# A change to a kernel

A Trainium2 kernel in raw Bass. Each change is traced through the code before it is run; then its result is given, and at the end why.

## The inputs

From the reference program:

~~~python
kernel_name = 'mk_xattn_seq_d2_seqx_r4_78b9ad'
~~~

The reference program's inputs, by name, type and shape:

~~~text
x: float32 [16, 128, 512]
ctx_2048: float32 [16, 128, 512]
L0_xattn_ln1_w: float32 [512]
L0_xattn_ln1_b: float32 [512]
L0_xattn_ln2_w: float32 [512]
L0_xattn_ln2_b: float32 [512]
L0_xattn_maa_x: float32 [512]
L0_xattn_maa_w1: float32 [512, 160]
L0_xattn_maa_w2: float32 [5, 32, 512]
L0_xattn_maa_stack: float32 [5, 512]
L0_xattn_time_decay: float32 [512]
L0_xattn_decay_w1: float32 [512, 64]
L0_xattn_decay_w2: float32 [64, 512]
L0_xattn_faaaa: float32 [32, 16]
L0_xattn_Wr: float32 [512, 512]
L0_xattn_Wk: float32 [512, 512]
L0_xattn_Wv: float32 [512, 512]
L0_xattn_Wg: float32 [512, 512]
L0_xattn_Wo: float32 [512, 512]
L0_xattn_gn_w: float32 [512]
L0_xattn_gn_b: float32 [512]
L0_xattn_ffn_maa_k: float32 [512]
L0_xattn_ffn_maa_r: float32 [512]
L0_xattn_ffn_Wk: float32 [512, 512]
L0_xattn_ffn_Wr: float32 [512, 512]
L0_xattn_ffn_Wv: float32 [512, 512]
L1_xattn_ln1_scale: float32 [512]
L1_xattn_ln1_offset: float32 [512]
L1_xattn_wq1: float32 [512, 2048]
L1_xattn_bq1: float32 [2048]
L1_xattn_wk1: float32 [512, 2048]
L1_xattn_bk1: float32 [2048]
L1_xattn_wv1: float32 [512, 2048]
L1_xattn_bv1: float32 [2048]
L1_xattn_wo1: float32 [2048, 512]
L1_xattn_bo1: float32 [512]
L1_xattn_bias_k1: float32 [1, 1, 16, 128]
L1_xattn_bias_v1: float32 [1, 1, 16, 128]
L1_xattn_ln2_scale: float32 [512]
L1_xattn_ln2_offset: float32 [512]
L1_xattn_wq2: float32 [512, 2048]
L1_xattn_bq2: float32 [2048]
L1_xattn_wk2: float32 [512, 2048]
L1_xattn_bk2: float32 [2048]
L1_xattn_wv2: float32 [512, 2048]
L1_xattn_bv2: float32 [2048]
L1_xattn_wo2: float32 [2048, 512]
L1_xattn_bo2: float32 [512]
L1_xattn_bias_k2: float32 [1, 1, 16, 128]
L1_xattn_bias_v2: float32 [1, 1, 16, 128]
L1_xattn_ln_mlp_scale: float32 [512]
L1_xattn_ln_mlp_offset: float32 [512]
L1_xattn_w_fc1: float32 [512, 2048]
L1_xattn_b_fc1: float32 [2048]
L1_xattn_w_fc2: float32 [2048, 512]
L1_xattn_b_fc2: float32 [512]
~~~

## The kernel

This version passes the check below. Parts that the changes do not touch are left out, as marked.

~~~python
from contextlib import ExitStack
import numpy as np
import concourse.bass as bass
from concourse import mybir
ALU = mybir.AluOpType
ACT = mybir.ActivationFunctionType
AX = mybir.AxisListType.X
F32 = mybir.dt.float32
FR = mybir.dt.float32r
P = 128
B, L, E = 16, 128, 512
EC = E // P
NQ = B // 4
QT = 4 * L
# ... lines 15 to 20 left out
VEC_NAMES = ["ln1_w", "ln1_b", "ln2_w", "ln2_b", "maa_x", "stack0", "stack1", "stack2", "stack3", "stack4",
             "time_decay", "faaaa", "gn_w", "gn_b", "ffn_maa_k", "ffn_maa_r",
             "s1", "o1", "s2", "o2", "s3", "o3"]
VEC = {n: i * EC for i, n in enumerate(VEC_NAMES)}
NV = len(VEC_NAMES) * EC
class Steps:
    def __init__(self, engine, sem, base=0):
        self.engine, self.sem, self.base, self.n = engine, sem, base, 0
    def link(self, instruction):
        self.n += 1
        instruction.then_inc(self.sem, 1)
        self.engine.wait_ge(self.sem, self.base + self.n)
def mm3(pe, out, lhs, rhs, first, last):
    pe.matmul(out, lhs[0], rhs[0], start=first, stop=False)
    pe.matmul(out, lhs[0], rhs[1], start=False, stop=False)
    return pe.matmul(out, lhs[1], rhs[0], start=False, stop=last)
# ... lines 37 to 42 left out
        ins = v.bn_aggr(mv[:, b, :], stats[:, b, :])
    ins.then_inc(stats_ready, 1)
def layernorm_dve(v, x4, xn4, stats, mv, std, rstd, bn_done, stats_ready, std_ready, xn0_ready, n, link):
    layernorm_stats(v, x4, stats, mv, rstd, bn_done, stats_ready, n)
    v.wait_ge(std_ready, n + 1)
    link(v.reciprocal(rstd[:, :], std[:, :]))
    for b in range(4):
        v.tensor_scalar(xn4[:, b, :], x4[:, b, :], mv[:, b, 0:1], rstd[:, b:b + 1], ALU.subtract,
                        ALU.mult).then_inc(xn0_ready, 1)
def time_mix(nc, io, x2):
# ... lines 53 to 55 left out
    with ExitStack() as ctx:
        def sb(n, s, d=F32):
            return ctx.enter_context(nc.sbuf_tensor("tm_" + n, s, d))
        def ps(n, s):
            return ctx.enter_context(nc.psum_tensor("tm_" + n, s, F32))
        def sem(n):
            return ctx.enter_context(nc.semaphore("tm_" + n))
        vec = sb("vec", [P, NV])
        ident = sb("ident", [P, P])
# ... lines 65 to 79 left out
        xq = sb("xq", [P, 4, E])
        stats = sb("stats", [P, 4, 6])
        mv = sb("mv", [P, 4, 2])
        std = sb("std", [P, 4])
        rstd = sb("rstd", [P, 4])
        s0 = sb("s0", [P, EC, HS, 4])
        xn = sb("xn", [P, EC, 4, L + 1])
        sx = sb("sx", [P, EC, QT])
        xf = sb("xf", [P, EC, QT])
        x_hi = sb("x_hi", [P, EC, QT], FR)
        x_lo = sb("x_lo", [P, EC, QT], FR)
# ... lines 91 to 102 left out
        const_in, small_in = sem("const_in"), sem("small_in")
        w_in, w_hi_ready, w_ready = [sem("w_in0"), sem("w_in1")], sem("w_hi_ready"), sem("w_ready")
        x_in, s0_in, res_in, x2_out, quad_done = sem("x_in"), sem("s0_in"), sem("res_in"), sem("x2_out"), sem("quad_done")
        bn_done = sem("bn_done")
        stats_ready, std_ready, xn0_ready = sem("stats_ready"), sem("std_ready"), sem("xn0_ready")
        xnT_full, xn_ready, prev_ready = sem("xnT_full"), sem("xn_ready"), sem("prev_ready")
        xf_ready, hi_ready, split_ready, x_used = sem("xf_ready"), sem("hi_ready"), sem("split_ready"), sem("x_used")
# ... lines 110 to 112 left out
        dve_step, v_hi_ready, v_split_ready = sem("dve_step"), sem("v_hi_ready"), sem("v_split_ready")
# ... lines 114 to 119 left out
        ready = sem("ready")
# ... lines 121 to 124 left out
        raw = [rr, gg]
# ... lines 126 to 128 left out
        DVE_STEPS = 1 + 4 + 8 + 3
# ... lines 130 to 145 left out
        def _(sp):
# ... lines 147 to 153 left out
            sp.dma_start(xq[:], io["x"][0:4].rearrange("b t e -> t b e")).then_inc(x_in, 16)
            for j in range(5):
                if j >= 2:
                    sp.wait_ge(w_ready, 2 + j - 1)
                sp.dma_start(raw[j % 2][:], io["l0w"][j]).then_inc(w_in[j % 2], 16)
            def quad(q, last):
                if not isinstance(q, int) or q > 0:
                    sp.wait_ge(scanned, q * (2 * HALVES))
                sp.dma_start(s0[:], io["s0"][bass.ds(q, 1)].rearrange("a p c d b -> (a p) c d b")).then_inc(s0_in, 16)
                if not last:
                    sp.wait_ge(xn0_ready, q * 4 + 4)
                    sp.dma_start(xq[:], io["x"][bass.ds(q * 4 + 4, 4)].rearrange("b t e -> t b e")).then_inc(x_in, 16)
                sp.wait_ge(acc_full, q * 4 + 4)
                sp.dma_start(sx[:], io["x"][bass.ds(q * 4, 4)].rearrange("b t e -> t b e")).then_inc(res_in, 16)
                sp.wait_ge(quad_done, q + 1)
                sp.dma_start(x2[bass.ds(q * 4, 4)].rearrange("b t e -> t b e"), sx[:]).then_inc(x2_out, 16)
# ... lines 170 to 173 left out
            sp.wait_ge(x2_out, NQ * 16 + 16)
        @block.gpsimd
        def _(gp):
            gp.memset(eps[:], EPS).then_inc(ready, 1)
            gp.memset(wd[:], 0.0).then_inc(ready, 1)
            gp.memset(kk[:, :, :, 0:1], 1.0).then_inc(ready, 1)
            gp.memset(vv[:, :, :, 0:1], 0.0).then_inc(ready, 1)
            gp.memset(h5e[0:1, 0:1], 0.0).then_inc(x2_out, 16)
            with gp.Fori(0, NQ) as q:
                for t in range(HALVES):
                    if t >= 4:
                        gp.wait_ge(rs_used, q * HALVES + (t - 3))
                    gp.wait_ge(scanned, q * (2 * HALVES) + 2 * (t + 1))
                    g = t // 8
                    gp.tensor_tensor(prod[t % 4], state[t % 2], rr[:, g:g + 1, :].broadcast_to([P, 2, QT]), ALU.mult).then_inc(rs_ready, 1)
        @block.scalar
        def _(act):
            act.wait_ge(small_in, 48)
            act.activation(spread_v[:].rearrange("p a b -> p (a b)"), raw_spread, ACT.Copy).then_inc(w_hi_ready, 1)
            act.activation(lora1[0][:], raw_lora1, ACT.Copy).then_inc(w_hi_ready, 1)
            act.activation(dec1[0][:], raw_dec1, ACT.Copy).then_inc(w_hi_ready, 1)
            for j in range(5):
                act.wait_ge(w_in[j % 2], 16 * (j // 2 + 1))
                act.activation(w_hi[:, j], raw[j % 2][:], ACT.Copy).then_inc(w_hi_ready, 1)
            act.wait_ge(ready, 4)
            act.wait_ge(const_in, N_CONST)
            act.wait_ge(w_ready, 7)
            with act.Fori(0, NQ) as q:
                def hi(j, c):
                    act.wait_ge(xf_ready, q * (4 * J) + (4 * j + c + 1))
                    if j > 0:
                        x_used_wait(act, q, j - 1, c)
                    act.activation(x_hi[:, c, :], xf[:, c, :], ACT.Copy).then_inc(hi_ready, 1)
                def decay(f):
# ... lines 208 to 211 left out
                    act.activation(ew[:], pj[(3 + f) % 2][:], ACT.Exp, bias=vec[:, col:col + 1]).then_inc(pj_free, 1)
                    act.wait_ge(pj_free, q * 7 + (3 + f + 1))
                    act.activation(wd[:, f, :, 1:L], quad3(ew[:])[:, :, 0:L - 1], ACT.Exp, scale=-1.0).then_inc(ew_ready, 1)
                def evacuate(j):
                    for f in range(EC):
# ... lines 217 to 219 left out
                        elif j == 3:
                            ins = act.activation(kk[:, f, :, 1:L + 1], quad3(vb[:, f, :]), ACT.Copy)
                        elif j == 4:
                            ins = act.activation(vv[:, f, :, 1:L + 1], quad3(vb[:, f, :]), ACT.Copy)
# ... lines 224 to 226 left out
                act.wait_ge(stats_ready, q + 1)
                act.activation(std[:, :], mv[:, :, 1], ACT.Sqrt, bias=eps[:]).then_inc(std_ready, 1)
                for c in range(EC):
                    act.wait_ge(xnT_full, q * 4 + (c + 1))
                    act.activation(xn[:, c, :, 1:L + 1], quad3(vb[:, c, :]), ACT.Identity,
                                   bias=vec[:, VEC["ln1_b"] + c:VEC["ln1_b"] + c + 1],
                                   scale=vec[:, VEC["ln1_w"] + c:VEC["ln1_w"] + c + 1]).then_inc(xn_ready, 1)
# ... lines 234 to 257 left out
                for c in range(EC):
                    act.activation(quad3(x_hi[:, c, :]), vv[:, c, :, 0:L], ACT.Copy).then_inc(v_hi_ready, 1)
                act.wait_ge(s0_in, q * 16 + 16)
                for t in range(HALVES):
                    act.wait_ge(vb_full, q * HALVES + (t + 1))
                    d = 2 * (t % 8)
                    act.activation(vb[:, 2 * (t % 2):2 * (t % 2) + 2, 0:QT:L], s0[:, t // 8, d:d + 2, :], ACT.Copy).then_inc(s0_set, 1)
                for c in range(EC):
                    act.wait_ge(cent_ready, q * 4 + (c + 1))
                    act.activation(quad3(xf[:, c, :]), vv[:, c, :, 1:L + 1], ACT.Square).then_inc(sq_ready, 1)
                act.wait_ge(var_full, q + 1)
                act.activation(ew[:], mx[0][:], ACT.Sqrt, bias=eps[:]).then_inc(gstd_ready, 1)
                for c in range(EC):
                    act.wait_ge(y_ready, q * 4 + (c + 1))
                    act.activation(x_hi[:, c, :], xf[:, c, :], ACT.Copy).then_inc(y_hi_ready, 1)
        @block.vector
        def _(v):
            v.wait_ge(w_hi_ready, 3)
            v.tensor_tensor(lora1[1][:], raw_lora1, lora1[0][:], ALU.subtract).then_inc(w_ready, 1)
            v.tensor_tensor(dec1[1][:], raw_dec1, dec1[0][:], ALU.subtract).then_inc(w_ready, 1)
            for j in range(5):
                v.wait_ge(w_hi_ready, 3 + j + 1)
                v.tensor_tensor(w_lo[:, j], raw[j % 2][:], w_hi[:, j], ALU.subtract).then_inc(w_ready, 1)
            v.wait_ge(ready, 4)
            v.wait_ge(const_in, N_CONST)
            v.wait_ge(w_ready, 7)
            with v.Fori(0, NQ) as q:
                steps = Steps(v, dve_step, q * DVE_STEPS)
                link = steps.link
                v.wait_ge(x_in, q * 16 + 16)
                layernorm_dve(v, xq, xf, stats, mv, std, rstd, bn_done, stats_ready, std_ready, xn0_ready, q, link)
                v.tensor_copy(xn[:, :, :, 0], prev[:, :, bass.ds(q * 4, 4)]).then_inc(prev_ready, 1)
                v.wait_ge(prev_ready, q + 1)
                v.wait_ge(x2_out, q * 16 + 16)
                for c in range(EC):
                    v.wait_ge(xn_ready, q * 4 + (c + 1))
                    link(v.tensor_tensor(quad3(sx[:, c, :]), xn[:, c, :, 0:L], xn[:, c, :, 1:L + 1], ALU.subtract))
                    if c == 0:
                        v.wait_ge(xnT_full, q * 4 + 4)
                    m = VEC["maa_x"] + c
                    v.scalar_tensor_tensor(out=quad3(xf[:, c, :]), in0=quad3(sx[:, c, :]), scalar=vec[:, m:m + 1],
                                           in1=xn[:, c, :, 1:L + 1], op0=ALU.mult, op1=ALU.add).then_inc(xf_ready, 1)
                def lo(j, c):
                    v.wait_ge(hi_ready, q * (4 * J) + (4 * j + c + 1))
                    v.tensor_tensor(x_lo[:, c, :], xf[:, c, :], x_hi[:, c, :], ALU.subtract).then_inc(split_ready, 1)
                for c in range(EC):
                    lo(0, c)
                for j in range(1, J):
                    for c in range(EC):
                        s = VEC["stack%d" % MIX[j]] + c
                        n = (j - 1) * 4 + c
                        v.wait_ge(split_ready, q * (4 * J) + (4 * (j - 1) + c + 1))
                        v.wait_ge(mx_full, q * 20 + (n + 1))
                        v.scalar_tensor_tensor(out=xf[:, c, :], in0=mx[n % 2][:], scalar=vec[:, s:s + 1],
                                               in1=sx[:, c, :], op0=ALU.add, op1=ALU.mult).then_inc(mx_free, 1)
# ... lines 313 to 315 left out
                        v.tensor_tensor(quad3(xf[:, c, :]), quad3(xf[:, c, :]), xn[:, c, :, 1:L + 1], ALU.add).then_inc(xf_ready, 1)
                    lo(j, EC - 1)
                v.wait_ge(f_free, q * 16 + 8)
                for c in range(EC):
                    u = VEC["faaaa"] + c
                    v.scalar_tensor_tensor(out=quad3(sx[:, c, :]), in0=quad3(rr[:, c, :]), scalar=vec[:, u:u + 1],
                                           in1=kk[:, c, :, 1:L + 1], op0=ALU.mult, op1=ALU.mult).then_inc(ruk_ready, 1)
                for c in range(EC):
                    v.wait_ge(v_hi_ready, q * 4 + (c + 1))
                    v.tensor_tensor(quad3(x_lo[:, c, :]), vv[:, c, :, 0:L], quad3(x_hi[:, c, :]), ALU.subtract).then_inc(v_split_ready, 1)
                v.wait_ge(v_split_ready, q * 4 + 4)
                for c in range(EC):
                    v.wait_ge(bonus_full, q * 4 + (c + 1))
                    v.tensor_tensor(vv[:, c, :, 1:L + 1], quad3(pj[c % 2][:]), vv[:, c, :, 1:L + 1], ALU.mult).then_inc(bonus_used, 1)
                v.wait_ge(bonus_used, q * 4 + 4)
                def add_bonus(g):
                    v.wait_ge(acc_full, q * 4 + (g + 1))
                    v.tensor_tensor(vv[:, g, :, 1:L + 1], quad3(mx[g % 2][:]), vv[:, g, :, 1:L + 1], ALU.add).then_inc(att_ready, 1)
                for t in range(HALVES):
# ... lines 335 to 338 left out
                    v.tensor_tensor(pair4, pair4, kk[:, g:g + 1, :, 0:L].broadcast_to([P, 2, 4, L]), ALU.mult).then_inc(kv_ready, 1)
# ... lines 340 to 342 left out
                    for d in range(2):
                        v.tensor_tensor_scan(state[t % 2][:, d, :], wd[:, g].rearrange("p b t -> p (b t)"), pair[:, d, :], 0.0,
                                             ALU.mult, ALU.add).then_inc(scanned, 1)
# ... lines 346 to 349 left out
                for c in range(EC):
                    v.wait_ge(mean_full, q * 4 + (c + 1))
                    v.tensor_tensor(vv[:, c, :, 1:L + 1], vv[:, c, :, 1:L + 1], quad3(pj[c % 2][:]), ALU.subtract).then_inc(cent_ready, 1)
                v.wait_ge(gstd_ready, q + 1)
                v.reciprocal(ew[:], ew[:]).then_inc(grstd_ready, 1)
                for c in range(EC):
                    v.wait_ge(unpacked, q * 4 + (c + 1))
                    link(v.tensor_tensor(quad3(xf[:, c, :]), vv[:, c, :, 1:L + 1], quad3(vb[:, c, :]), ALU.mult))
                    w, b_ = VEC["gn_w"] + c, VEC["gn_b"] + c
                    link(v.tensor_scalar(xf[:, c, :], xf[:, c, :], vec[:, w:w + 1], vec[:, b_:b_ + 1], ALU.mult, ALU.add))
                    v.tensor_tensor(xf[:, c, :], xf[:, c, :], gg[:, c, :], ALU.mult).then_inc(y_ready, 1)
                    if c > 0:
                        v.wait_ge(y_hi_ready, q * 4 + c)
                        v.tensor_tensor(x_lo[:, c - 1, :], xf[:, c - 1, :], x_hi[:, c - 1, :], ALU.subtract).then_inc(y_split_ready, 1)
                v.wait_ge(y_hi_ready, q * 4 + EC)
                v.tensor_tensor(x_lo[:, EC - 1, :], xf[:, EC - 1, :], x_hi[:, EC - 1, :], ALU.subtract).then_inc(y_split_ready, 1)
                v.wait_ge(res_in, q * 16 + 16)
                for b in range(4):
                    v.wait_ge(wo_full, q * 4 + (b + 1))
                    ins = v.tensor_tensor(sx[:, b, :], sx[:, b, :], wo_bank[b][:], ALU.add)
                    if b < 3:
                        link(ins)
                ins.then_inc(quad_done, 1)
                assert steps.n == DVE_STEPS
        @block.tensor
        def _(pe):
            pe.wait_ge(const_in, N_CONST)
            pe.wait_ge(w_ready, 7)
            with pe.Fori(0, NQ) as q:
                def mix(j, c):
                    if j >= J:
                        return
                    m, n = MIX[j], (j - 1) * 4 + c
                    if n >= 2:
                        pe.wait_ge(mx_free, q * 20 + (n - 1))
                    if m < 4:
                        lhs, rhs = lora2[32 * m:32 * m + 32, c * P:(c + 1) * P], h5[32 * m:32 * m + 32, :]
                    else:
                        lhs, rhs = lora2e[:, c * P:(c + 1) * P], h5e[:]
                    pe.matmul(mx[n % 2][:], lhs, rhs, start=True, stop=True).then_inc(mx_full, 1)
                def stage(j, c):
                    pe.wait_ge(split_ready, q * (4 * J) + (4 * j + c + 1))
                    x = (x_hi[:, c, :], x_lo[:, c, :])
                    first, last = c == 0, c == EC - 1
                    if j == 0:
                        for k, rows in ((0, P), (1, LORA)):
                            ins = mm3(pe, pj[k][0:rows, :], [t[:, c, k * P:k * P + rows] for t in lora1], x, first, last)
                            if last:
                                ins.then_inc(pj_full, 1)
                    elif j == 1:
                        if first:
                            pe.wait_ge(pj_free, q * 7 + 1)
                        ins = mm3(pe, pj[0][0:64, :], [t[:, c, :] for t in dec1], x, first, last)
                        if last:
                            ins.then_inc(pj_full, 1)
                    else:
                        for f in range(EC):
                            if first and j > 2:
                                pe.wait_ge(f_free, q * 16 + ((j - 3) * 4 + f + 1))
                            ins = mm3(pe, vb[:, f, :], [t[:, j - 2, c, f * P:(f + 1) * P] for t in (w_hi, w_lo)], x, first, last)
# ... lines 410 to 416 left out
                for b in range(4):
                    pe.wait_ge(xn0_ready, q * 4 + (b + 1))
                    for c in range(EC):
                        ins = pe.transpose(vb[:, c, b * P:(b + 1) * P], xf[:, b, c * P:(c + 1) * P], ident[:])
                        if b == 3:
                            ins.then_inc(xnT_full, 1)
# ... lines 423 to 425 left out
                for c in range(EC):
                    mix(1, c)
                for j in range(1, J):
# ... lines 429 to 432 left out
                    mix(j + 1, 0)
                    mix(j + 1, 1)
# ... lines 435 to 437 left out
                    mix(j + 1, 2)
# ... lines 439 to 441 left out
                    mix(j + 1, 3)
# ... lines 443 to 446 left out
                for c in range(EC):
# ... lines 448 to 452 left out
                    pe.matmul(pj[c % 2][:], head_sum[:], sx[:, c, :], start=True, stop=True).then_inc(bonus_full, 1)
                def spread(t):
# ... lines 455 to 460 left out
                    for e in range(2):
                        d = 2 * (t % 8) + e
                        pe.matmul(vb[:, 2 * (t % 2) + e, :], spread_v[:, d, :], x_hi[:, g, :], start=True, stop=False)
                        ins = pe.matmul(vb[:, 2 * (t % 2) + e, :], spread_v[:, d, :], x_lo[:, g, :], start=False, stop=True)
# ... lines 465 to 472 left out
                        ins = pe.matmul(mx[g % 2][:], pick_k[:, HS - 1 - d:HS - 1 - d + P], prod[t % 4][:, e, :], start=d == 0, stop=d == 15)
                    ins.then_inc(rs_used, 1)
                    if t % 8 == 7:
                        pe.wait_ge(rs_used, q * HALVES + (t + 1))
                        pe.nop().then_inc(acc_full, 1)
                pe.wait_ge(f_free, q * 16 + 16)
                spread(0)
                spread(1)
                for t in range(HALVES):
                    spread(t + 2)
                    if t >= 1:
                        accumulate(t - 1)
                accumulate(HALVES - 1)
                for c in range(EC):
                    pe.wait_ge(att_ready, q * 4 + (c + 1))
                    if c >= 2:
                        pe.wait_ge(cent_ready, q * 4 + (c - 1))
                    pe.matmul(pj[c % 2][:], head_mean[:], vv[:, c, :, 1:L + 1], start=True, stop=True).then_inc(mean_full, 1)
                for c in range(EC):
                    pe.wait_ge(sq_ready, q * 4 + (c + 1))
                    ins = pe.matmul(mx[0][32 * c:32 * c + 32, :], head_mean4[:], xf[:, c, :], start=True, stop=True)
                ins.then_inc(var_full, 1)
                pe.wait_ge(grstd_ready, q + 1)
                for c in range(EC):
                    pe.matmul(vb[:, c, :], unpack[:, c, :], ew[:], start=True, stop=True).then_inc(unpacked, 1)
                for c in range(EC):
                    pe.wait_ge(y_split_ready, q * 4 + (c + 1))
                    for b in range(4):
                        ins = mm3(pe, wo_bank[b][:], (x_hi[:, c, b * P:(b + 1) * P], x_lo[:, c, b * P:(b + 1) * P]),
                                  (w_hi[:, 4, c, :], w_lo[:, 4, c, :]), c == 0, c == EC - 1)
                        if c == EC - 1:
                            ins.then_inc(wo_full, 1)
def channel_mix(nc, io, x2, x3):
    with ExitStack() as ctx:
        def sb(n, s, d=F32):
            return ctx.enter_context(nc.sbuf_tensor("cm_" + n, s, d))
        def ps(n, s):
            return ctx.enter_context(nc.psum_tensor("cm_" + n, s, F32))
        def sem(n):
            return ctx.enter_context(nc.semaphore("cm_" + n))
        vec = sb("vec", [P, NV])
# ... lines 514 to 667 stand in the diff
    RING = 2
    STAGE = 6 * 16 + 4 * 16 + HT + 2
    HALF = 2 * STAGE + 4 * 16
    KW = L + 2
    BANK_TR, BANK_SC, BANK_PV, BANK_BV = 2, 4, 6, 7
    LN_BANKS = (2, 3, 6, 7)
    ORDER = (0, 1, 2, 3, 4, 5)
    ORDER_FIRST = (1, 3, 4, 5, 0, 2)
    HV = {"bq": 0, "bk": 1, "bv": 2, "bias_k": 3, "bias_v": 4}
    with ExitStack() as ctx:
        def sb(n, s, d=F32):
            return ctx.enter_context(nc.sbuf_tensor("ca_" + n, s, d))
        def two(n, s):
            return (sb(n + "_hi", s, FR), sb(n + "_lo", s, FR))
        def sem(n):
            return ctx.enter_context(nc.semaphore("ca_" + n))
        vec = sb("vec", [P, NV])
        hv = sb("hv", [P, 11 * NH])
        ident = sb("ident", [P, P])
        eps = sb("eps", [P, 1])
        bo = sb("bo", [P, 3, E])
        bias_k = two("bias_k", [P, 2 * NH])
        c2 = two("ctx", [P, EC, HT * L])
        h2 = two("h", [P, EC, HT * L])
        xres = sb("xres", [P, HT, E])
        lt = sb("lt", [P, 4, E])
        lh = sb("lh", [P, EC, QT])
        stats = sb("stats", [P, 4, 6])
        mv = sb("mv", [P, 4, 2])
        std = sb("std", [P, 4])
        rstd = sb("rstd", [P, 4])
        sq, sk, sv = sb("sq", [P, EC, 256]), sb("sk", [P, EC, 256]), sb("sv", [P, EC, 256])
        so = sb("so", [P, 2, E])
        gelu = sk[:].rearrange("p (k a) m -> p k (a m)", k=2)
        wq, wk, wv = two("wq", [P, EC, 256]), two("wk", [P, EC, 256]), two("wv", [P, EC, 256])
        wo = two("wo", [P, 2, E])
        qT = [two("q%d" % i, [P, QT]) for i in range(2)]
        kT = [two("k%d" % i, [P, 4, KW]) for i in range(2)]
        vT = two("v", [P, 4, 256])
        pr = [sb("pr%d" % i, [P, 4, KW]) for i in range(2)]
        pT = [two("pt%d" % i, [P, QT]) for i in range(2)]
        cT = [two("ct%d" % i, [P, QT]) for i in range(2)]
# ... lines 710 to 716 left out
        bvs = sb("bvs", [NH, E])
        pbT = sb("pbT", [NH, HT * L])
        ps = ctx.enter_context(nc.psum_tensor("ca_ps", [P, 8, QT], F32))
        const_in, ready, bk_hi, bk_split = sem("const_in"), sem("ready"), sem("bk_hi"), sem("bk_split")
        x_in, c_in, out_done = [[sem("%s%d" % (n, quad)) for quad in range(2)] for n in ("x_in", "c_in", "out_done")]
# ... lines 722 to 725 left out
        bn_done, stats_ready, std_ready, xn0_ready = sem("bn_done"), sem("stats_ready"), sem("std_ready"), sem("xn0_ready")
        ln_step, lnT_full, lh_ready, h_hi, h_split = sem("ln_step"), sem("lnT_full"), sem("lh_ready"), sem("h_hi"), sem("h_split")
# ... lines 728 to 752 left out
        def attention_slots(engine, h, st, first_slot, slot, last_slot):
            first_slot(Slot(h, st, 0, 0, attn=False))
            slot(Slot(h, st, 0, 1))
            with engine.Fori(1, G) as g:
# ... lines 757 to 768 left out
        def mlp_slots(engine, h, slot, second_norm, next_ctx):
# ... lines 770 to 773 left out
            with engine.Fori(1, G) as g:
# ... lines 775 to 780 left out
        def head_col(st, kind, g, hd):
            return hv[:, bass.ds(g * 2 + ((st * 5 + HV[kind]) * NH + hd), 1)]
        block = ctx.enter_context(nc.Block())
        @block.sync
        def _(sp):
            for tile, name in ((vec, "vec"), (ident, "ident"), (hv, "head_vec"), (bo, "bo")):
                sp.dma_start(tile[:], io[name]).then_inc(const_in, 16)
# ... lines 788 to 790 left out
            for quad, tile in ((0, lh), (1, lt)):
                sp.dma_start(tile[:], io["ctxT"][:, :, quad * QT:(quad + 1) * QT]).then_inc(c_in[quad], 16)
            with sp.Fori(0, 2) as h:
                for quad in range(2):
                    sp.wait_ge(out_done[quad], h * 16 + 16)
                    sp.dma_start(xres[:, quad * 4:quad * 4 + 4, :],
                                 x3[bass.ds(h * HT + quad * 4, 4)].rearrange("b t e -> t b e")).then_inc(x_in[quad], 16)
                for st in range(2):
                    with sp.Fori(0, G) as g:
                        gq, gk = h * 24 + (st * 8 + g), h * 16 + (st * 8 + g)
                        sp.wait_ge(wv_split, gk + 1)
                        sp.dma_start(sv[:], io["wv"][bass.ds(g + (st * 8 + 1), 1)].rearrange("a p c m -> (a p) c m")).then_inc(wv_in, 16)
                        sp.wait_ge(wo_split, gq + 1)
                        sp.dma_start(so[:], io["wo"][bass.ds(g + st * 8, 1)].rearrange("a p c m -> (a p) c m")).then_inc(wo_in, 16)
                        sp.wait_ge(wq_split, (gq + 1) * 2)
                        sp.dma_start(sq[:], io["wq"][bass.ds(g + (st * 8 + 1), 1)].rearrange("a p c m -> (a p) c m")).then_inc(wq_in, 16)
                        sp.wait_ge(wk_split, gk + 1)
                        sp.dma_start(sk[:], io["wk"][bass.ds(g + (st * 8 + 1), 1)].rearrange("a p c m -> (a p) c m")).then_inc(wk_in, 16)
                def mlp_weights(g):
                    gq = h * 24 + (16 + g)
                    sp.wait_ge(wo_split, gq + 1)
                    sp.dma_start(so[:], io["wo"][bass.ds(g + 16, 1)].rearrange("a p c m -> (a p) c m")).then_inc(wo_in, 16)
                    sp.wait_ge(wq_split, (gq + 1) * 2)
                    sp.dma_start(sq[:], io["wq"][bass.ds(g + 17, 1)].rearrange("a p c m -> (a p) c m")).then_inc(wq_in, 16)
                def other_ctx(quad):
                    sp.dma_start(lh[:], io["ctxT"][:, :, bass.ds(h * (-HT * L) + (HT * L + quad * QT), QT)]).then_inc(c_in[quad], 16)
# ... lines 817 to 822 left out
                with sp.Fori(2, G) as g:
                    mlp_weights(g)
                for quad in range(2):
                    sp.wait_ge(evacuated, h * HALF + (HALF + RING - 4 * (1 - quad)))
                    sp.dma_start(out[bass.ds(h * HT + quad * 4, 4)].rearrange("b t e -> t b e"),
                                 xres[:, quad * 4:quad * 4 + 4, :]).then_inc(out_done[quad], 16)
# ... lines 829 to 831 left out
        def _(gp):
            gp.memset(eps[:], EPS).then_inc(ready, 1)
            gp.memset(dbias[:], 0.0).then_inc(ready, 1)
            for hd in range(2):
                gp.memset(kT[hd][0][:, :, L + 1:KW].bitcast(F32), 0.0).then_inc(ready, 1)
                gp.memset(kT[hd][1][:, :, L + 1:KW].bitcast(F32), 0.0).then_inc(ready, 1)
            for s, n in ((out_done[0], 16), (out_done[1], 16), (wo_split, 1), (evacuated, RING), (exp_done, 1),
                         (ct_split, 1), (tr_full, 2)):
                gp.memset(pb[0:1, 0, 0:1], 0.0).then_inc(s, n)
                gp.drain()
            gp.wait_ge(const_in, 64)
            with gp.Fori(0, 2) as h:
                for st in range(3):
                    for quad in range(2):
                        gp.wait_ge(xn0_ready, (h * 3 + st) * 8 + (quad * 4 + 4))
                        for b in range(quad * 4, quad * 4 + 4):
                            ins = gp.tensor_tensor(xres[:, b, :], xres[:, b, :], bo[:, st, :], ALU.add)
                        ins.then_inc(bo_added, 1)
        @block.scalar
        def _(act):
            def split_q(gq, k):
                act.wait_ge(wq_in, (gq + 1) * 16)
                act.activation(wq[0][:, :, k * P:(k + 1) * P], sq[:, :, k * P:(k + 1) * P], ACT.Copy).then_inc(wq_hi, 1)
            def split_one(w, raw, w_in, w_hi, g):
                act.wait_ge(w_in, (g + 1) * 16)
                act.activation(w[0][:], raw[:], ACT.Copy).then_inc(w_hi, 1)
            def project_hi(S, i):
# ... lines 859 to 861 left out
                if k >= 4:
                    act.activation(vT[0][:, (k - 4) * 2:(k - 4) * 2 + 2, :].rearrange("p b m -> p (b m)"), src, ACT.Copy).then_inc(p_hi, 1)
# ... lines 864 to 879 left out
            def probs_hi(S, hd):
                act.wait_ge(tr_full, S.n * 2 + (hd - 1 + 2))
                act.activation(pT[hd][0][:], ps[:, BANK_TR + hd, :], ACT.Copy).then_inc(pt_hi, 1)
# ... lines 883 to 886 left out
            def roots(j, quad):
                act.wait_ge(stats_ready, j * 2 + (quad + 1))
                act.activation(std[:, :], mv[:, :, 1], ACT.Sqrt, bias=eps[:]).then_inc(std_ready, 1)
            def h_his(st, j, quad):
# ... lines 891 to 893 left out
                for c in (2, 3):
                    w, b_ = VEC["s%d" % (st + 1)] + c, VEC["o%d" % (st + 1)] + c
                    act.activation(lh[:, c, :], ps[:, LN_BANKS[c], :], ACT.Identity, bias=vec[:, b_:b_ + 1],
                                   scale=vec[:, w:w + 1]).then_inc(lh_act, 1)
                for c in range(EC):
# ... lines 899 to 902 left out
                    act.activation(h2[0][:, c, quad * QT:(quad + 1) * QT], lh[:, c, :], ACT.Copy).then_inc(h_hi, 1)
            def ctx_hi(quad, tile, n):
                act.wait_ge(c_in[quad], n * 16 + 16)
                act.activation(c2[0][:, :, quad * QT:(quad + 1) * QT], tile[:], ACT.Copy).then_inc(c_hi, 1)
            def first_slot(S):
# ... lines 908 to 913 left out
                if S.st > 0:
                    roots(j, 1)
                project_hi(S, 2)
                project_hi(S, 3)
                if S.st == 0:
                    roots(j, 0)
                    roots(j, 1)
# ... lines 921 to 924 left out
            def last_slot(S):
                act.wait_ge(ring_full, S.ring)
                exps(S, 0)
                act.activation(bvs[:], ps[0:NH, BANK_BV, :], ACT.Copy).then_inc(bvs_ready, 1)
# ... lines 929 to 931 left out
                roots(S.h * 3 + (S.st + 1), 0)
# ... lines 933 to 958 left out
            def mlp_slot(S):
# ... lines 960 to 963 left out
                if S.proj:
                    for k in range(2):
# ... lines 966 to 968 left out
                        act.activation(gelu[:, k, :], ps[:, BANK_SC + k, :], ACT.Gelu,
                                       bias=hv[:, bass.ds(S.g * 2 + (10 * NH + k), 1)]).then_inc(gelu_ready, 1)
# ... lines 971 to 973 left out
                        act.activation(S.u[k][0][:], gelu[:, k, :], ACT.Copy).then_inc(u_hi, 1)
            act.wait_ge(const_in, 64)
            act.activation(bias_k[0][:].rearrange("p (s h) -> p s h", s=2),
                           hv[:, 0:10 * NH].rearrange("p (s k h) -> p s k h", s=2, k=5)[:, :, HV["bias_k"], :], ACT.Copy).then_inc(bk_hi, 1)
            act.wait_ge(ready, 6)
# ... lines 979 to 990 left out
        def _(v):
            def split_q(gq, k):
                v.wait_ge(wq_hi, gq * 2 + (k + 1))
                v.tensor_tensor(wq[1][:, :, k * P:(k + 1) * P], sq[:, :, k * P:(k + 1) * P], wq[0][:, :, k * P:(k + 1) * P],
                                ALU.subtract).then_inc(wq_split, 1)
            def split_one(w, raw, w_hi, w_split, g):
                v.wait_ge(w_hi, g + 1)
                v.tensor_tensor(w[1][:], raw[:], w[0][:], ALU.subtract).then_inc(w_split, 1)
            def add_output(idx, b, bank):
                v.wait_ge(ring_full, idx + 1)
                v.tensor_tensor(xres[:, b, :], xres[:, b, :], ps[:, bank, :], ALU.add).then_inc(evacuated, 1)
            def project_lo(S, i):
# ... lines 1003 to 1005 left out
                if k >= 4:
                    tiles = [t[:, (k - 4) * 2:(k - 4) * 2 + 2, :].rearrange("p b m -> p (b m)") for t in vT]
                    v.tensor_tensor(tiles[1], src, tiles[0], ALU.subtract).then_inc(evacuated, 1)
                    return
                hd = k // 2
                if k % 2 == 0:
                    v.scalar_tensor_tensor(out=qT[hd][1][:], in0=src, scalar=head_col(S.st, "bq", S.g, hd),
                                           in1=qT[hd][0][:], op0=ALU.add, op1=ALU.subtract).then_inc(evacuated, 1)
                else:
# ... lines 1015 to 1018 left out
                    v.scalar_tensor_tensor(out=kT[hd][1][:, :, 0:L], in0=src.rearrange("p (b t) -> p b t", b=4),
                                           scalar=head_col(S.st, "bk", S.g, hd), in1=kT[hd][0][:, :, 0:L],
                                           op0=ALU.add, op1=ALU.subtract).then_inc(evacuated, 1)
# ... lines 1022 to 1230 left out
            def transpose(S, hd):
                pe.wait_ge(norm_done, S.n * 2 + (hd - 1))
                for b in range(4):
                    ins = pe.transpose(ps[:, BANK_TR + hd, b * L:(b + 1) * L], pr[hd][:, b, 0:L], ident[:])
                ins.then_inc(tr_full, 1)
# ... lines 1236 to 1350 left out
def build(nc, io, out):
    x2 = nc.dram_tensor("x2_dram", (B, L, E), F32, kind="Internal").ap()
    time_mix(nc, io, x2)
    x3 = nc.dram_tensor("x3_dram", (B, L, E), F32, kind="Internal").ap()
# ... lines 1355 to 1418 left out
~~~

## The check

Each version is built for the chip and then run in the instruction-level simulator with its race detector on. The run must end, and the outputs must be finite and agree with the reference within bounds. A version can fail by a data race, a semaphore race, a deadlock, NaN or inf, wrong values, a read of memory that it has not written, or a refusal by the build. The simulator fills memory that was never written with NaN and refuses most reads of bytes that still belong to an earlier tile.

## Change 1, to the kernel above

~~~diff
--- before.py
+++ after.py
@@ -514,154 +514,222 @@
         ident = sb("ident", [P, P])
         prev = sb("prev", [P, EC, B])
         eps = sb("eps", [P, 1])
+        rest = sb("rest", [1, 1])
         w_hi = sb("w_hi", [P, 3, EC, E], FR)
         w_lo = sb("w_lo", [P, 3, EC, E], FR)
         xq = sb("xq", [P, 4, E])
+        xres = sb("xres", [P, 4, E])
         stats = sb("stats", [P, 4, 6])
         mv = sb("mv", [P, 4, 2])
         std = sb("std", [P, 4])
         rstd = sb("rstd", [P, 4])
+        lnx = sb("lnx", [P, 4, E])
         xn = sb("xn", [P, EC, 4, L + 1])
         sx = sb("sx", [P, EC, QT])
         xf = [sb("xk", [P, EC, QT]), sb("xr", [P, EC, QT])]
         x_hi = [sb("xk_hi", [P, EC, QT], FR), sb("xr_hi", [P, EC, QT], FR)]
         x_lo = [sb("xk_lo", [P, EC, QT], FR), sb("xr_lo", [P, EC, QT], FR)]
+        relu = sb("relu", [P, EC, QT])
+        k2_hi = sb("k2_hi", [P, EC, QT], FR)
+        k2_lo = sb("k2_lo", [P, EC, QT], FR)
         gate = sb("gate", [P, 4, E])
+        gy = sb("gy", [P, 4, E])
         tr = ps("tr", [P, 4, QT])
         mm = ps("mm", [P, 4, QT])
         const_in, w_in, w_hi_ready, w_ready = sem("const_in"), [sem("w_in%d" % j) for j in range(3)], sem("w_hi_ready"), sem("w_ready")
-        x_in, x3_out, quad_done, ready = sem("x_in"), sem("x3_out"), sem("quad_done"), sem("ready")
+        x_in, res_in, x3_out, added, ready = sem("x_in"), sem("res_in"), sem("x3_out"), sem("added"), sem("ready")
         bn_done, stats_ready, std_ready, xn0_ready = sem("bn_done"), sem("stats_ready"), sem("std_ready"), sem("xn0_ready")
-        xnT_full, xn_ready, prev_ready = sem("xnT_full"), sem("xn_ready"), sem("prev_ready")
-        xf_ready, hi_ready, split_ready = sem("xf_ready"), sem("hi_ready"), sem("split_ready")
-        k_full, r_full, y_full = sem("k_full"), sem("r_full"), sem("y_full")
+        ln_step, xnT_full, xn_ready, prev_ready = sem("ln_step"), sem("xnT_full"), sem("xn_ready"), sem("prev_ready")
+        sx_ready, xf_ready, hi_ready, split_ready = sem("sx_ready"), sem("xf_ready"), sem("hi_ready"), sem("split_ready")
+        k_full, r_full, y_full, relu_ready = sem("k_full"), sem("r_full"), sem("y_full"), sem("relu_ready")
         k2_ready, k2_hi_ready, k2_split_ready = sem("k2_ready"), sem("k2_hi_ready"), sem("k2_split_ready")
-        gate_ready, gated, dve_step = sem("gate_ready"), sem("gated"), sem("dve_step")
-        DVE_STEPS = 1 + 4 + 4 + 3
+        gate_ready, gated = sem("gate_ready"), sem("gated")
+        raw = [gate, relu, gy]
         block = ctx.enter_context(nc.Block())
         @block.sync
         def _(sp):
-            raw = [gate, xf[0], xf[1]]
+            sp.dma_start(xq[:], x2[0:4].rearrange("b t e -> t b e")).then_inc(x_in, 16)
             for tile, name in ((vec, "vec"), (ident, "ident"), (prev, "prev0")):
                 sp.dma_start(tile[:], io[name]).then_inc(const_in, 16)
             for j in range(3):
                 sp.dma_start(raw[j][:], io["l0w"][5 + j]).then_inc(w_in[j], 16)
-            with sp.Fori(0, NQ) as q:
-                sp.wait_ge(quad_done, q + 1)
+            def load_and_store(q, more):
+                if more:
+                    sp.wait_ge(xn0_ready, q * 4 + 4)
+                    sp.dma_start(xq[:], x2[bass.ds(q * 4 + 4, 4)].rearrange("b t e -> t b e")).then_inc(x_in, 16)
                 sp.wait_ge(x3_out, q * 16 + 16)
-                sp.dma_start(xq[:], x2[bass.ds(q * 4, 4)].rearrange("b t e -> t b e")).then_inc(x_in, 16)
-                sp.wait_ge(quad_done, q + 2)
-                sp.dma_start(x3[bass.ds(q * 4, 4)].rearrange("b t e -> t b e"), xq[:]).then_inc(x3_out, 16)
+                sp.dma_start(xres[:], x2[bass.ds(q * 4, 4)].rearrange("b t e -> t b e")).then_inc(res_in, 16)
+                sp.wait_ge(added, q * 4 + 4)
+                sp.dma_start(x3[bass.ds(q * 4, 4)].rearrange("b t e -> t b e"), xres[:]).then_inc(x3_out, 16)
+            with sp.Fori(0, NQ - 1) as q:
+                load_and_store(q, True)
+            load_and_store(NQ - 1, False)
             sp.wait_ge(x3_out, NQ * 16 + 16)
         @block.gpsimd
         def _(gp):
             gp.memset(eps[:], EPS).then_inc(ready, 1)
-            gp.memset(sx[0:1, 0, 0:1], 0.0).then_inc(x3_out, 16)
+            gp.memset(rest[:], 0.0).then_inc(x3_out, 16)
         @block.scalar
         def _(act):
-            raw = [gate, xf[0], xf[1]]
-            for j in range(3):
+            def split_w(j):
                 act.wait_ge(w_in[j], 16)
                 act.activation(w_hi[:, j], raw[j][:], ACT.Copy).then_inc(w_hi_ready, 1)
-            act.wait_ge(const_in, 48)
-            act.wait_ge(ready, 1)
-            act.wait_ge(w_ready, 3)
-            with act.Fori(0, NQ) as q:
+            def roots(q):
                 act.wait_ge(stats_ready, q + 1)
                 act.activation(std[:, :], mv[:, :, 1], ACT.Sqrt, bias=eps[:]).then_inc(std_ready, 1)
+            def normalised(q):
                 act.wait_ge(xnT_full, q + 1)
                 for c in range(EC):
                     act.activation(xn[:, c, :, 1:L + 1], tr[:, c, :].rearrange("p (b t) -> p b t", b=4), ACT.Identity,
                                    bias=vec[:, VEC["ln2_b"] + c:VEC["ln2_b"] + c + 1],
                                    scale=vec[:, VEC["ln2_w"] + c:VEC["ln2_w"] + c + 1]).then_inc(xn_ready, 1)
-                for j in range(2):
-                    for c in range(EC):
-                        act.wait_ge(xf_ready, q * 8 + 4 * j + c + 1)
-                        act.activation(x_hi[j][:, c, :], xf[j][:, c, :], ACT.Copy).then_inc(hi_ready, 1)
-                for c in range(EC):
-                    act.wait_ge(k2_ready, q * 4 + c + 1)
-                    act.activation(x_hi[0][:, c, :], xf[0][:, c, :], ACT.Copy).then_inc(k2_hi_ready, 1)
-                for b in range(4):
-                    act.wait_ge(r_full, q * 4 + b + 1)
+            def mix_hi(q, j):
+                for c in range(EC):
+                    act.wait_ge(xf_ready, q * 8 + (4 * j + c + 1))
+                    act.activation(x_hi[j][:, c, :], xf[j][:, c, :], ACT.Copy).then_inc(hi_ready, 1)
+            def square(q):
+                for c in range(EC):
+                    act.wait_ge(k_full, q * 4 + (c + 1))
+                    act.activation(relu[:, c, :], mm[:, c, :], ACT.Relu).then_inc(relu_ready, 1)
+                for c in range(EC):
+                    act.wait_ge(k2_ready, q * 4 + (c + 1))
+                    act.activation(k2_hi[:, c, :], xf[0][:, c, :], ACT.Copy).then_inc(k2_hi_ready, 1)
+            def gates(q):
+                for b in range(4):
+                    act.wait_ge(r_full, q * 4 + (b + 1))
                     act.activation(gate[:, b, :], tr[:, b, :], ACT.Sigmoid).then_inc(gate_ready, 1)
+            split_w(0)
+            act.wait_ge(ready, 1)
+            roots(0)
+            act.wait_ge(const_in, 48)
+            normalised(0)
+            mix_hi(0, 0)
+            split_w(1)
+            mix_hi(0, 1)
+            split_w(2)
+            act.wait_ge(w_ready, 3)
+            with act.Fori(0, NQ - 1) as q:
+                roots(q + 1)
+                square(q)
+                normalised(q + 1)
+                mix_hi(q + 1, 0)
+                gates(q)
+                mix_hi(q + 1, 1)
+            square(NQ - 1)
+            gates(NQ - 1)
         @block.vector
         def _(v):
-            raw = [gate, xf[0], xf[1]]
-            v.memset(std[:], 1.0).then_inc(quad_done, 1)
-            for j in range(3):
+            def split_w(j):
                 v.wait_ge(w_hi_ready, j + 1)
                 v.tensor_tensor(w_lo[:, j], raw[j][:], w_hi[:, j], ALU.subtract).then_inc(w_ready, 1)
-            v.wait_ge(const_in, 48)
-            v.wait_ge(w_ready, 3)
-            with v.Fori(0, NQ) as q:
-                steps = Steps(v, dve_step, q * DVE_STEPS)
-                link = steps.link
+            def link(q):
+                def step(ins):
+                    ins.then_inc(ln_step, 1)
+                    v.wait_ge(ln_step, q + 1)
+                return step
+            def norm(q):
                 v.wait_ge(x_in, q * 16 + 16)
-                layernorm_dve(v, xq, xf[0], stats, mv, std, rstd, bn_done, stats_ready, std_ready, xn0_ready, q, link)
+                layernorm_dve(v, xq, lnx, stats, mv, std, rstd, bn_done, stats_ready, std_ready, xn0_ready, q, link(q))
+            def shift(q):
                 v.tensor_copy(xn[:, :, :, 0], prev[:, :, bass.ds(q * 4, 4)]).then_inc(prev_ready, 1)
                 v.wait_ge(prev_ready, q + 1)
                 for c in range(EC):
-                    v.wait_ge(xn_ready, q * 4 + c + 1)
-                    link(v.tensor_tensor(sx[:, c, :].rearrange("p (b t) -> p b t", b=4), xn[:, c, :, 0:L],
-                                         xn[:, c, :, 1:L + 1], ALU.subtract))
-                for j, name in ((0, "ffn_maa_k"), (1, "ffn_maa_r")):
-                    for c in range(EC):
-                        if j == 0 and c == 0:
-                            v.wait_ge(xnT_full, q + 1)
-                        m = VEC[name] + c
-                        v.scalar_tensor_tensor(out=xf[j][:, c, :].rearrange("p (b t) -> p b t", b=4),
-                                               in0=sx[:, c, :].rearrange("p (b t) -> p b t", b=4), scalar=vec[:, m:m + 1],
-                                               in1=xn[:, c, :, 1:L + 1], op0=ALU.mult, op1=ALU.add).then_inc(xf_ready, 1)
-                    for c in range(EC):
-                        v.wait_ge(hi_ready, q * 8 + 4 * j + c + 1)
-                        v.tensor_tensor(x_lo[j][:, c, :], xf[j][:, c, :], x_hi[j][:, c, :], ALU.subtract).then_inc(split_ready, 1)
-                v.wait_ge(k_full, q * 4 + 4)
-                for c in range(EC):
-                    link(v.tensor_copy(sx[:, c, :], mm[:, c, :]))
-                    v.scalar_tensor_tensor(out=xf[0][:, c, :], in0=mm[:, c, :], scalar=0.0, in1=sx[:, c, :],
-                                           op0=ALU.max, op1=ALU.mult).then_inc(k2_ready, 1)
-                for c in range(EC):
-                    v.wait_ge(k2_hi_ready, q * 4 + c + 1)
-                    v.tensor_tensor(x_lo[0][:, c, :], xf[0][:, c, :], x_hi[0][:, c, :], ALU.subtract).then_inc(k2_split_ready, 1)
-                for b in range(4):
-                    v.wait_ge(gate_ready, q * 4 + b + 1)
-                    v.wait_ge(y_full, q * 4 + b + 1)
-                    v.tensor_tensor(sx[:, b, :], gate[:, b, :], mm[:, b, :], ALU.mult).then_inc(gated, 1)
-                    v.wait_ge(gated, q * 4 + b + 1)
-                    ins = v.tensor_tensor(xq[:, b, :], xq[:, b, :], sx[:, b, :], ALU.add)
-                    if b < 3:
-                        link(ins)
-                ins.then_inc(quad_done, 1)
-                assert steps.n == DVE_STEPS
+                    v.wait_ge(xn_ready, q * 4 + (c + 1))
+                    v.tensor_tensor(sx[:, c, :].rearrange("p (b t) -> p b t", b=4), xn[:, c, :, 0:L],
+                                    xn[:, c, :, 1:L + 1], ALU.subtract).then_inc(sx_ready, 1)
+            def mix(q, j, name):
+                for c in range(EC):
+                    v.wait_ge(sx_ready, q * 4 + (c + 1))
+                    m = VEC[name] + c
+                    v.scalar_tensor_tensor(out=xf[j][:, c, :].rearrange("p (b t) -> p b t", b=4),
+                                           in0=sx[:, c, :].rearrange("p (b t) -> p b t", b=4), scalar=vec[:, m:m + 1],
+                                           in1=xn[:, c, :, 1:L + 1], op0=ALU.mult, op1=ALU.add).then_inc(xf_ready, 1)
+                for c in range(EC):
+                    v.wait_ge(hi_ready, q * 8 + (4 * j + c + 1))
+                    v.tensor_tensor(x_lo[j][:, c, :], xf[j][:, c, :], x_hi[j][:, c, :], ALU.subtract).then_inc(split_ready, 1)
+            def square(q):
+                for c in range(EC):
+                    v.wait_ge(relu_ready, q * 4 + (c + 1))
+                    v.tensor_tensor(xf[0][:, c, :], relu[:, c, :], relu[:, c, :], ALU.mult).then_inc(k2_ready, 1)
+                for c in range(EC):
+                    v.wait_ge(k2_hi_ready, q * 4 + (c + 1))
+                    v.tensor_tensor(k2_lo[:, c, :], xf[0][:, c, :], k2_hi[:, c, :], ALU.subtract).then_inc(k2_split_ready, 1)
+            def add(q):
+                v.wait_ge(res_in, q * 16 + 16)
+                for b in range(4):
+                    v.wait_ge(gate_ready, q * 4 + (b + 1))
+                    v.wait_ge(y_full, q * 4 + (b + 1))
+                    v.tensor_tensor(gy[:, b, :], gate[:, b, :], mm[:, b, :], ALU.mult).then_inc(gated, 1)
+                    v.wait_ge(gated, q * 4 + (b + 1))
+                    v.tensor_tensor(xres[:, b, :], xres[:, b, :], gy[:, b, :], ALU.add).then_inc(added, 1)
+            v.memset(std[:], 1.0)
+            norm(0)
+            split_w(0)
+            v.wait_ge(const_in, 48)
+            shift(0)
+            mix(0, 0, "ffn_maa_k")
+            split_w(1)
+            mix(0, 1, "ffn_maa_r")
+            split_w(2)
+            with v.Fori(0, NQ - 1) as q:
+                v.wait_ge(xnT_full, q + 1)
+                norm(q + 1)
+                square(q)
+                shift(q + 1)
+                v.wait_ge(k2_split_ready, q * 4 + 4)
+                mix(q + 1, 0, "ffn_maa_k")
+                v.wait_ge(gate_ready, q * 4 + 4)
+                mix(q + 1, 1, "ffn_maa_r")
+                add(q)
+            square(NQ - 1)
+            add(NQ - 1)
         @block.tensor
         def _(pe):
-            pe.wait_ge(const_in, 48)
-            pe.wait_ge(w_ready, 3)
-            with pe.Fori(0, NQ) as q:
-                for b in range(4):
-                    pe.wait_ge(xn0_ready, q * 4 + b + 1)
+            def transpose(q):
+                for b in range(4):
+                    pe.wait_ge(xn0_ready, q * 4 + (b + 1))
                     for c in range(EC):
-                        ins = pe.transpose(tr[:, c, b * P:(b + 1) * P], xf[0][:, b, c * P:(c + 1) * P], ident[:])
+                        ins = pe.transpose(tr[:, c, b * P:(b + 1) * P], lnx[:, b, c * P:(c + 1) * P], ident[:])
                 ins.then_inc(xnT_full, 1)
+            def keys(q, read=None):
                 for f in range(EC):
+                    if read is not None:
+                        pe.wait_ge(gated, read + (f + 1))
                     for c in range(EC):
-                        pe.wait_ge(split_ready, q * 8 + c + 1)
+                        pe.wait_ge(split_ready, q * 8 + (c + 1))
                         ins = mm3(pe, mm[:, f, :], (w_hi[:, 0, c, f * P:(f + 1) * P], w_lo[:, 0, c, f * P:(f + 1) * P]),
                                   (x_hi[0][:, c, :], x_lo[0][:, c, :]), c == 0, c == EC - 1)
                     ins.then_inc(k_full, 1)
-                pe.wait_ge(xn_ready, q * 4 + 4)
-                for b in range(4):
+            def receptances(q, busy):
+                for b in range(4):
+                    if busy:
+                        pe.wait_ge(xn_ready, q * 4 + (4 + b + 1))
                     for c in range(EC):
-                        pe.wait_ge(split_ready, q * 8 + 4 + c + 1)
+                        pe.wait_ge(split_ready, q * 8 + (4 + c + 1))
                         ins = mm3(pe, tr[:, b, :], (x_hi[1][:, c, b * P:(b + 1) * P], x_lo[1][:, c, b * P:(b + 1) * P]),
                                   (w_hi[:, 1, c, :], w_lo[:, 1, c, :]), c == 0, c == EC - 1)
                     ins.then_inc(r_full, 1)
+            def values(q):
                 for b in range(4):
                     for c in range(EC):
                         pe.wait_ge(k2_split_ready, q * 4 + (c + 1 if b == 0 else 4))
-                        ins = mm3(pe, mm[:, b, :], (x_hi[0][:, c, b * P:(b + 1) * P], x_lo[0][:, c, b * P:(b + 1) * P]),
+                        ins = mm3(pe, mm[:, b, :], (k2_hi[:, c, b * P:(b + 1) * P], k2_lo[:, c, b * P:(b + 1) * P]),
                                   (w_hi[:, 2, c, :], w_lo[:, 2, c, :]), c == 0, c == EC - 1)
                     ins.then_inc(y_full, 1)
+            pe.wait_ge(const_in, 48)
+            transpose(0)
+            pe.wait_ge(xn_ready, 4)
+            pe.wait_ge(w_ready, 1)
+            keys(0)
+            with pe.Fori(0, NQ - 1) as q:
+                transpose(q + 1)
+                pe.wait_ge(w_ready, 2)
+                receptances(q, True)
+                pe.wait_ge(w_ready, 3)
+                values(q)
+                keys(q + 1, q * 4)
+            receptances(NQ - 1, False)
+            values(NQ - 1)
 def cross_attend(nc, io, x3, out):
     HT = 8
     G = NH // 2
~~~

### Trace

**Step 1. Hunks, in order.**
- SBUF: adds `rest`, `xres`, `lnx`, `relu`, `k2_hi`, `k2_lo`, `gy`. PSUM `tr` and `mm` stay at four banks each.
- Semaphores: adds `res_in`, `added`, `ln_step`, `sx_ready`, `relu_ready`; drops `quad_done`, `dve_step`. Raw weights land in `[gate, relu, gy]`.
- sync: prefetches `xq` one quad ahead; the residual gets its own load into `xres`.
- gpsimd: the x3_out seed now writes `rest`.
- scalar and vector: prologue, loop over `NQ - 1` = 3 trips, epilogue. Relu moves to scalar; a multiply squares it.
- tensor: transpose(q+1), receptances(q), values(q), keys(q+1).

**Step 2. Space.** Per partition: `w_hi` and `w_lo` 49152 bytes, `xn` 8256. `xq`, `xres`, `lnx`, `sx`, `relu`, `k2_hi`, `k2_lo`, `gate`, `gy` are 9 × 8192 = 73728. `xf`, `x_hi`, `x_lo` are 3 × 16384 = 49152. With small tiles the sum is near 182000 against about 208 KiB (212992). It fits.

**Step 3. sync, by hand.** The first `xq` load follows time_mix's `sp.wait_ge(x2_out, NQ * 16 + 16)` on the same engine, so x2 has landed. q=0: `xn0_ready` 4 frees `xq`, since all four `tensor_scalar` reads are done; quad 1 is loaded. `x3_out` 16 comes only from gpsimd, because the first store is issued later. `xres` loads, `added` 4, store. q=1 waits `x3_out` 32, the store of quad 0, before refilling `xres`. The q=3 call loads no `xq`. Each of `x_in`, `res_in`, `x3_out` has one DMA in flight, so full multiples of 16 are unambiguous.

**Step 4. Is `v.memset(std[:], 1.0)`, now without an increment, racing scalar's Sqrt into `std`?** The memset precedes norm(0) on vector. Scalar writes `std` only after `stats_ready` 1, attached to a later vector instruction. The Trainium skill says the VectorE queue is strict FIFO and that the next op does not start until the pipe empties, so the later increment follows the memset. Nothing reads the 1.0 before Sqrt: `reciprocal` waits `std_ready`. Ordered.

**Step 5. Prologue for a cycle.** Scalar split_w(0) needs only `w_in[0]`; roots(0) needs norm(0)'s stats; vector waits `std_ready` 1, then link(0) waits `ln_step` 1, with one link per norm. Vector split_w(0) needs `w_hi_ready` 1. Tensor transpose(0) needs `xn0_ready` 1..4. normalised(0) takes `xnT_full` 1; shift(0) takes `xn_ready` 1..4; mix(0,0) and mix_hi(0,0) trade `xf_ready` and `hi_ready` 1..4. Both engines then take split_w(1), mix 1, split_w(2) in the same order. No cycle. The raw bytes: scalar's `w_ready` 3 precedes its first write to `relu` and `gate`; vector writes `gy` after its own read and after `w_hi_ready` 3.

**Step 6. Loop trip q=0 for a cycle.**
- Vector: `xnT_full` 1, norm(1) with scalar roots(1), then square(0).
- Scalar square(0) needs `k_full` 1..4 from keys(0), already in tensor's prologue; `relu_ready` 1..4, `k2_ready` 1..4, `k2_hi_ready` 1..4 follow.
- normalised(1) needs `xnT_full` 2: transpose(1) waits only `xn0_ready` 5..8. Then vector shift(1), mix(1,0), with scalar mix_hi(1,0).
- gates(0) needs `r_full` 1..4; receptances(0, True) needs `xn_ready` 5..8, already given by normalised(1).
- Vector `gate_ready` 4, mix(1,1), add(0). Tensor values(0) needs `k2_split_ready` 4; keys(1) needs `gated` 1..4 from add(0).

Everything advances. Trip q=1 shifts each value by one quad. At q=2 norm(3) uses the load sync issued in its q=2 call.

**Step 7. PSUM `tr`.** Receptances write bank b after `q * 4 + (4 + b + 1)`, so normalised(q+1) has read that bank. Does transpose(q+1) overwrite receptances(q-1) before gates read them? It waits on norm(q+1), which follows add(q-1) on vector, which waited `gate_ready` for all four. The epilogue call with `busy` False is the suspicious one: receptances(3) writes over receptances(2). Its first wait is `split_ready` 3*8+5 = 29, produced by mix(3,1), which follows vector's `gate_ready` 2*4+4 = 12. gates(2) has therefore read all four banks, and normalised(3) was waited for by receptances(2). Protected.

**Step 8. PSUM `mm`.** values(q) bank 0 waits `k2_split_ready` q*4+1, which follows a scalar k2_hi issued after all four Relu reads. keys(q+1) bank f waits `gated` q*4+f+1, the very read of that bank. Scalar reads bank c after its own `k_full` while tensor is in later banks. No bank is shared.

**Step 9. SBUF reuse.**
- `lnx`: norm(q+1) waits `xnT_full` q+1.
- `xn`: normalised(q+1) follows transpose(q+1), hence norm(q+1), hence mix(q,1) on vector.
- `k2_hi`, `k2_lo`: rewritten after `k_full` of quad q; keys(q) follows values(q-1) on tensor, and matmuls complete in program order per the skill's TensorE page.
- `x_hi[0]`: after square(q)'s `k_full`; `x_lo[0]` after `hi_ready`. `x_hi[1]`: after gates(q)'s `r_full` q*4+4.
- `xf[0]`: mix(q,0) waits `hi_ready` before square(q) overwrites it; mix(q+1,0) waits `k2_split_ready` q*4+4, which implies scalar's k2_hi read.
- `relu`: rewritten after `k2_ready` of the previous quad. `gate`: gates(q) follows xf_ready of quad q+1, after add(q-1).

Outside `layernorm_stats`, vector read-after-write pairs go through `sx_ready`, `prev_ready`, `hi_ready`, `k2_hi_ready`, `gated` and `ln_step`.

**Step 10. Counts and arithmetic.** `xf_ready`, `hi_ready`, `split_ready` are 8 per quad in order j=0, j=1 on every engine. relu(k) times itself equals the old max(k,0)·k. `xres` receives residual plus gate·y. The body of layernorm_stats is partly left out; its index argument becomes q+1 where norm is called, and norms run once per quad 0..3.

**Step 11. Weighing.** No fault was found. The riskiest new access is the epilogue's unguarded write of `tr` in `receptances(NQ - 1, False)`; it is closed by `v.wait_ge(gate_ready, q * 4 + 4)` before `mix(q + 1, 1, "ffn_maa_r")`. A smaller doubt is the unsignalled memset of `std`. The forecast is a pass.

Verdict before the run: it passes the check (chance of passing: 88 in 100).

### Result

The version passed the check.

## Why change 1 passed

A near version failed with a data race:

~~~text
RaceCondition: Single-core race (core 0)
WRITE(cm_sx) without proper synchronization with prior op WRITE(cm_sx) which is Pool instruction #143, but this WRITE is only synchronized with Pool instructions through #142.
Prior Instruction I-2570 :  PL Memset out=[dt.float32@cm_sx_set:[[2048, 1], [1, 1]]] mode=Const constant=0  update:S[cm_x3_out]+=16
Current Instruction I-2742 : DVE TensorTensor wait:S[cm_xn_ready]>=1 out=[dt.float32@cm_sx_set:[[2048, 128], [1, 512]]] in=[dt.float32@cm_xn_set:[[2064, 128], [129, 4], [1, 128]], dt.float32@cm_xn_set+1:[[2064, 128], [129, 4], [1, 128]]] op=AluOpType.subtract  update:S[cm_sx_ready]++1
~~~

From that version to this one:

~~~diff
--- before.py
+++ after.py
@@ -515,4 +515,5 @@
         prev = sb("prev", [P, EC, B])
         eps = sb("eps", [P, 1])
+        rest = sb("rest", [1, 1])
         w_hi = sb("w_hi", [P, 3, EC, E], FR)
         w_lo = sb("w_lo", [P, 3, EC, E], FR)
@@ -568,5 +569,5 @@
         def _(gp):
             gp.memset(eps[:], EPS).then_inc(ready, 1)
-            gp.memset(sx[0:1, 0, 0:1], 0.0).then_inc(x3_out, 16)
+            gp.memset(rest[:], 0.0).then_inc(x3_out, 16)
         @block.scalar
         def _(act):
@@ -691,6 +692,8 @@
                         ins = pe.transpose(tr[:, c, b * P:(b + 1) * P], lnx[:, b, c * P:(c + 1) * P], ident[:])
                 ins.then_inc(xnT_full, 1)
-            def keys(q):
+            def keys(q, read=None):
                 for f in range(EC):
+                    if read is not None:
+                        pe.wait_ge(gated, read + (f + 1))
                     for c in range(EC):
                         pe.wait_ge(split_ready, q * 8 + (c + 1))
@@ -718,8 +721,6 @@
             pe.wait_ge(xn_ready, 4)
             pe.wait_ge(w_ready, 1)
+            keys(0)
             with pe.Fori(0, NQ - 1) as q:
-                pe.wait_ge(added, q * 4)
-                keys(q)
-                pe.wait_ge(gate_ready, q * 4)
                 transpose(q + 1)
                 pe.wait_ge(w_ready, 2)
@@ -727,6 +728,5 @@
                 pe.wait_ge(w_ready, 3)
                 values(q)
-            pe.wait_ge(added, NQ * 4 - 4)
-            keys(NQ - 1)
+                keys(q + 1, q * 4)
             receptances(NQ - 1, False)
             values(NQ - 1)
~~~

The seed of `x3_out` is the place that broke in the near version. In the kernel before the change it wrote `sx[0:1, 0, 0:1]` safely: `sp.wait_ge(x3_out, q * 16 + 16)` stood before the `xq` load that raised `x_in`, and vector waited for `x_in` before writing `sx`.

The change removes that chain. The first `xq` load is issued without waiting for `x3_out`. Quad 0's `x3_out` wait now first gates the `xres` load, whose `res_in` vector awaits in `add`, long after `shift(0)` has written `sx`.

The near version kept the seed in `sx`. Its message names the pair: I-2570, the Pool memset that raises `cm_x3_out`, and I-2742, the DVE subtract into `cm_sx`. That write is synchronized with Pool only through #142, while the seed is #143. #142 is likely the `eps` memset, ordered through `ready`, scalar's Sqrt and `std_ready`.

The rule, from the message, is that two engines' writes to the same bytes need a synchronizing chain. `gp.memset(rest[:], 0.0).then_inc(x3_out, 16)` keeps it by writing a tile that no other printed line touches. The near version's differing tensor order was not reached by this message. The simulator pass settles nothing about a chip.

The trace in hindsight. The forecast was right. Steps 3 and 6 to 9 support it by following the waits, but the deciding risk was missed: step 1 notes that the seed "now writes `rest`", and no step asks why `sx` would race. Step 11 ranks the `tr` write riskiest instead; its closing line does hold, with `split_ready` 29 and `gate_ready` 12.

Step 9 is false for the epilogue: "gates(q) follows xf_ready of quad q+1" has no quad 4 at q=3. There scalar's `square(3)` waits for `k2_ready` 13 to 16, produced after `add(2)` on vector, which protects `gate`. Step 4 overstates its source: the skill's VectorE page also says that the drain is not a data-visibility fence and that an instruction that is not held starts earlier.

Step 10 rested on left-out lines of `layernorm_stats`. The pass settles, for the simulator only, that doubt and the unsignalled `std` memset.

To carry over. When a prefetch moves a load ahead of a semaphore wait, check whether that wait also ordered the dummy write that seeds the semaphore; if it did, the seed's target needs another order or bytes of its own.
